# Second expert's gate and up projections moved ahead of the denominators, with new PSUM bank assignments and a reordered VectorE loop

A Trainium2 kernel in raw Bass, reviewed for correctness before it was run.

## The reference

~~~python
import numpy as np
import jax
import jax.numpy as jnp
def _softmax(x, axis=-1):
    return jax.nn.softmax(x, axis=axis)
def _gelu(x):
    return jax.nn.gelu(x, approximate=True)
def _silu(x):
    return jax.nn.silu(x)
def _sigmoid(x):
    return jax.nn.sigmoid(x)
def _layernorm(x, axis=-1, eps=1e-05):
    m = jnp.mean(x, axis=axis, keepdims=True)
    v = jnp.var(x, axis=axis, keepdims=True)
    return (x - m) / jnp.sqrt(v + eps)
def _scatter_add(tgt, idx, src, axis=0):
    return tgt.at[idx].add(src)
def _segment_sum(src, seg, n):
    return jax.ops.segment_sum(src, seg, n)
kernel_name = 'mk_prb_d1_jaxref_r4_00393f'
def setup_inputs(seed: int=0):
    np.random.seed(seed)
    _w = jnp.asarray
    def _L0_attn_setup():
        import jax, jax.numpy as jnp
        import numpy as np
        NUM_HEADS = 16
        EPS = 1e-05
        key = jax.random.key(seed)
        k1, k2, k3 = jax.random.split(key, 3)
        b, n, d = (2, 512, 256)
        x = jax.random.normal(k1, (b, n, d), dtype=jnp.float32)
        wqkv = jax.random.normal(k2, (d, 3 * d), dtype=jnp.float32) * (1.0 / np.sqrt(d))
        wo = jax.random.normal(k3, (d, d), dtype=jnp.float32) * (1.0 / np.sqrt(d))
        return {'x': x, 'wqkv': wqkv, 'wo': wo}
    _L0_attn_in = _L0_attn_setup()
    def _L0_ffn_setup():
        import jax, jax.numpy as jnp
        import numpy as np
        from jax import lax
        H = 256
        E = 8
        E_MLP = E - 4
        TOP_K = 2
        I = 128
        KC = 4
        SHARED_SCALE = 1.0
        key = jax.random.key(seed)
        ks = jax.random.split(key, 8)
        B, S = (4, 1024)
        s_h = 1.0 / np.sqrt(H)
        s_i = 1.0 / np.sqrt(I)
        return {'hidden_states': jax.random.normal(ks[0], (B, S, H), dtype=jnp.float32), 'Wr': jax.random.normal(ks[1], (H, E), dtype=jnp.float32) * s_h, 'router_bias': jnp.zeros((E,), dtype=jnp.float32), 'Wg': jax.random.normal(ks[2], (E_MLP, H, I), dtype=jnp.float32) * s_h, 'Wu': jax.random.normal(ks[3], (E_MLP, H, I), dtype=jnp.float32) * s_h, 'Wd': jax.random.normal(ks[4], (E_MLP, I, H), dtype=jnp.float32) * s_i, 'conv_w': jax.random.normal(ks[5], (KC, 1, H), dtype=jnp.float32) * (1.0 / np.sqrt(KC)), 'conv_b': jnp.zeros((H,), dtype=jnp.float32)}
    _L0_ffn_in = _L0_ffn_setup()
    _d = {'L0_attn_x': _L0_attn_in['x'], 'L0_attn_wqkv': _L0_attn_in['wqkv'], 'L0_attn_wo': _L0_attn_in['wo'], 'L0_ffn_Wr': _L0_ffn_in['Wr'], 'L0_ffn_router_bias': _L0_ffn_in['router_bias'], 'L0_ffn_Wg': _L0_ffn_in['Wg'], 'L0_ffn_Wu': _L0_ffn_in['Wu'], 'L0_ffn_Wd': _L0_ffn_in['Wd'], 'L0_ffn_conv_w': _L0_ffn_in['conv_w'], 'L0_ffn_conv_b': _L0_ffn_in['conv_b']}
    _x0 = _d['L0_attn_x']
    _d['L0_attn_x'] = jax.random.normal(jax.random.fold_in(jax.random.key(seed), 1), (8, 2048, 256), dtype=_x0.dtype)
    del _x0
    return _d
def reference(L0_attn_x, L0_attn_wqkv, L0_attn_wo, L0_ffn_Wr, L0_ffn_router_bias, L0_ffn_Wg, L0_ffn_Wu, L0_ffn_Wd, L0_ffn_conv_w, L0_ffn_conv_b):
    def _L0_attn_ref(x, wqkv, wo):
        import jax, jax.numpy as jnp
        import numpy as np
        NUM_HEADS = 16
        EPS = 1e-05
        b, n, d = x.shape
        h = NUM_HEADS
        hd = d // h
        qkv = x @ wqkv
        q, k, v = jnp.split(qkv, 3, axis=-1)
        q = jax.nn.relu(q)
        k = jax.nn.relu(k)
        split_heads = lambda t: t.reshape(b, n, h, hd).transpose(0, 2, 1, 3)
        q, k, v = (split_heads(q), split_heads(k), split_heads(v))
        kv = jnp.cumsum(k[..., :, None] * v[..., None, :], axis=2)
        num = jnp.einsum('bhnd,bhnde->bhne', q, kv)
        k_sum = jnp.cumsum(k, axis=2)
        den = jnp.einsum('bhnd,bhnd->bhn', q, k_sum)[..., None] + EPS
        y = num / den
        y = y.transpose(0, 2, 1, 3).reshape(b, n, d)
        return y @ wo
    def _L0_ffn_ref(hidden_states, Wr, router_bias, Wg, Wu, Wd, conv_w, conv_b):
        import jax, jax.numpy as jnp
        import numpy as np
        from jax import lax
        H = 256
        E = 8
        E_MLP = E - 4
        TOP_K = 2
        I = 128
        KC = 4
        SHARED_SCALE = 1.0
        B, S, Hd = hidden_states.shape
        T = B * S
        x = hidden_states.reshape(T, Hd)
        scores = jax.nn.sigmoid(x @ Wr)
        _, idx = lax.top_k(scores + router_bias, TOP_K)
        w = jnp.take_along_axis(scores, idx, axis=-1)
        w = w / (jnp.sum(w, axis=-1, keepdims=True) + 1e-09)
        cw = jnp.zeros((T, E), dtype=x.dtype).at[jnp.arange(T)[:, None], idx].add(w)
        g = jnp.einsum('th,ehi->tei', x, Wg)
        u = jnp.einsum('th,ehi->tei', x, Wu)
        hid = jax.nn.silu(g) * u
        mlp_out = jnp.einsum('tei,eih->teh', hid, Wd)
        routed = jnp.einsum('te,teh->th', cw[:, :E_MLP], mlp_out)
        routed = routed + cw[:, E_MLP:E_MLP + 1] * x
        routed = routed + cw[:, E_MLP + 2:E_MLP + 3] * x
        routed = routed + cw[:, E_MLP + 3:E_MLP + 4] * jax.nn.relu(x)
        routed = routed.reshape(B, S, Hd)
        shared = lax.conv_general_dilated(hidden_states, conv_w, window_strides=(1,), padding=[(KC - 1, 0)], dimension_numbers=('NHC', 'HIO', 'NHC'), feature_group_count=Hd) + conv_b
        return routed + SHARED_SCALE * shared
    x = L0_attn_x
    xn = _layernorm(x, axis=-1)
    x = x + _L0_attn_ref(xn, L0_attn_wqkv, L0_attn_wo) + _L0_ffn_ref(xn, L0_ffn_Wr, L0_ffn_router_bias, L0_ffn_Wg, L0_ffn_Wu, L0_ffn_Wd, L0_ffn_conv_w, L0_ffn_conv_b)
    return x
_drawn_inputs = setup_inputs
def setup_inputs(seed=0):
    import zlib
    import numpy as np
    out = dict(_drawn_inputs(seed))
    spreads = {'L0_ffn_router_bias': (0.0, 0.1), 'L0_ffn_conv_b': (0.0, 0.1)}
    factors = {}
    for name, (base, spread) in spreads.items():
        noise = np.random.default_rng([zlib.crc32(name.encode()), seed]).standard_normal(out[name].shape)
        drawn = base * np.exp(spread * noise) if base else spread * noise
        out[name] = jnp.asarray(drawn.astype(out[name].dtype))
    for name, factor in factors.items():
        out[name] = (out[name] * factor).astype(out[name].dtype)
    return out
~~~

## The kernel before

This version passed the check below.

~~~python
from contextlib import ExitStack
import concourse.bass as bass
from concourse import mybir
F32 = mybir.dt.float32
F32R = mybir.dt.float32r
U32 = mybir.dt.uint32
ALU = mybir.AluOpType
ACT = mybir.ActivationFunctionType
AX = mybir.AxisListType
P = 128
def layer_kernel(nc, x, wqkv, wo, w_router, router_bias, w_gate, w_up, w_down, conv_w, conv_b,
                 tables, expert_rows, out):
    n_seq, seq_len, D = x.shape
    E, _, I = w_gate.shape
    NR = w_router.shape[1]
    HD = 16
    C = D // P
    T = 4
    BT = T * P
    BPS = seq_len // BT
    TAPS = conv_w.shape[2]
    HALO = TAPS - 1
    EPS_LN, EPS_DEN, EPS_W = 1e-5, 1e-5, 1e-9
    VW = D + NR
    PAIRS = D // (2 * HD)
    PPG = PAIRS // C
    assert I == P and E == T and D == C * P and PPG == 4 and BPS == 4
    x_v = x.rearrange("s (b t p) c -> (s b) p t c", p=P, t=T)
    out_v = out.rearrange("s (b t p) c -> (s b) p t c", p=P, t=T)
    with ExitStack() as ctx:
        def sb(name, shape, dt=F32):
            return ctx.enter_context(nc.sbuf_tensor(name, shape, dt))
        def bank(name):
            return ctx.enter_context(nc.psum_tensor(name, [P, BT], F32))
        def sem(name):
            return ctx.enter_context(nc.semaphore(name))
        wqk_h, wqk_l = sb("wqk_h", [P, C, 2 * D], F32R), sb("wqk_l", [P, C, 2 * D], F32R)
        wvr_h, wvr_l = sb("wvr_h", [P, C, VW], F32R), sb("wvr_l", [P, C, VW], F32R)
        wgu_h, wgu_l = sb("wgu_h", [P, 2, E, C, I], F32R), sb("wgu_l", [P, 2, E, C, I], F32R)
        wd_h, wd_l = sb("wd_h", [P, E, D], F32R), sb("wd_l", [P, E, D], F32R)
        wo_h, wo_l = sb("wo_h", [P, C, D], F32R), sb("wo_l", [P, C, D], F32R)
        conv_ws = sb("conv_ws", [P, C, TAPS])
        conv_bs = sb("conv_bs", [P, C])
        bias_s = sb("bias_s", [P, NR])
        tables_s = sb("tables_s", [P, 3 * P + 2 + T * NR])
        ident_s = tables_s[:, 0:P]
        causal_s = tables_s[:, P:2 * P]
        same_head_s = tables_s[:, 2 * P:3 * P]
        parity_s = tables_s[:, 3 * P:3 * P + 2]
        iota_s = tables_s[:, 3 * P + 2:].rearrange("p (t n) -> p t n", t=T)
        sel = sb("sel", [2 * E, E, P], F32R)
        zeros = sb("zeros", [P, BT])
        half = sb("half", [P, T])
        spare = sb("spare", [P, 1])
        x_t = sb("x_t", [P, 2, T, D])
        xn = sb("xn", [P, T, D])
        stats = sb("stats", [P, T, 6])
        mv = sb("mv", [P, T, 2])
        negm = sb("negm", [P, T])
        vare = sb("vare", [P, T])
        rstd = sb("rstd", [P, T])
        xT = sb("xT", [P, C, HALO + BT])
        xh, xl = sb("xh", [P, C, BT], F32R), sb("xl", [P, C, BT], F32R)
        kT = sb("kT", [P, C, BT])
        kh, kl = sb("kh", [P, C, BT], F32R), sb("kl", [P, C, BT], F32R)
        qT = sb("qT", [P, C, BT])
        qh, ql = sb("qh", [P, C, 2, BT], F32R), sb("ql", [P, C, 2, BT], F32R)
        ksum = sb("ksum", [P, 2, C, BT])
        qks = sb("qks", [P, C, BT])
        den = sb("den", [P, C, BT])
        rden = sb("rden", [P, 2, C, P])
        vp = sb("vp", [P, T, PAIRS, 3, HD])
        score = sb("score", [P, T, NR])
        scoreb = sb("scoreb", [P, T, NR])
        top = sb("top", [P, T, 8])
        topi = sb("topi", [P, T, 8], U32)
        hot = sb("hot", [P, 2, T, NR])
        picked = sb("picked", [P, T, NR])
        wsum = sb("wsum", [P, 3, T])
        cw = sb("cw", [P, T, NR])
        c46 = sb("c46", [P, T, 1])
        cws = sb("cws", [P, T, 2 * E], F32R)
        cwT = sb("cwT", [2 * E, BT], F32R)
        sm = sb("sm", [P, 2, 2 * PAIRS, P])
        ktok = sb("ktok", [P, D])
        state = sb("state", [P, D])
        state_bd = sb("state_bd", [P, D])
        yT = sb("yT", [P, C, BT])
        yh, yl = sb("yh", [P, C, BT], F32R), sb("yl", [P, C, BT], F32R)
        sg = sb("sg", [P, 2, BT])
        gu = sb("gu", [P, BT])
        hid = sb("hid", [P, E, BT])
        hh, hl = sb("hh", [P, E, BT], F32R), sb("hl", [P, E, BT], F32R)
        cT = sb("cT", [P, 2, C, BT])
        same = qks[:, :, :].rearrange("p c n -> p (c n)").rearrange("p (t d) -> p t d", t=T)
        st_qkv = hid[:, :, :].rearrange("p e n -> p (e n)")[:, 0:C * 3 * D].rearrange("p (c n) -> p c n", c=C)
        st_g = sm[:, 0, 0:8, :].rearrange("p h n -> p (h n)").rearrange("p (e c i) -> p e c i", e=E, c=C)
        st_u = sm[:, 0, 8:16, :].rearrange("p h n -> p (h n)").rearrange("p (e c i) -> p e c i", e=E, c=C)
        st_d = yT[:, :, :].rearrange("p c n -> p (c n)").rearrange("p (e n) -> p e n", e=E)
        st_o = ksum[:, 0, 0, :].rearrange("p (c n) -> p c n", c=C)
        st_r = ksum[:, 0, 1, 0:C * NR].rearrange("p (c n) -> p c n", c=C)
        st_sel = ksum[0:2 * E, 1, 0, 0:E * P].rearrange("p (e n) -> p e n", e=E)
        R = [bank(f"ring{k}") for k in range(3)]
        SB = [bank(f"scores{k}") for k in range(2)]
        NUM, TR, ST = bank("num"), bank("turned"), bank("state_add")
        VB = R + [TR]
        KB, QB = [NUM, ST], SB
        XB = [R[0], R[1]]
        tables_in = sem("tables_in")
        qkv_in = sem("qkv_in")
        expert_in = sem("expert_in")
        out_in = sem("out_in")
        small_in = sem("small_in")
        w_split = sem("w_split")
        w_hi = sem("w_hi")
        set_up = sem("set_up")
        x_in = [sem("x_in0"), sem("x_in1")]
        stored = [sem("stored0"), sem("stored1")]
        s_stats = sem("s_stats")
        s_rstd = sem("s_rstd")
        s_xn = sem("s_xn")
        s_xtr = sem("s_xtr")
        s_xT = sem("s_xT")
        s_halo = sem("s_halo")
        s_xh = sem("s_xh")
        s_xl = sem("s_xl")
        s_kp = sem("s_kp")
        s_kT = sem("s_kT")
        s_kh = sem("s_kh")
        s_kl = sem("s_kl")
        s_qp = sem("s_qp")
        s_qT = sem("s_qT")
        s_qh = sem("s_qh")
        s_ql = sem("s_ql")
        s_vp = sem("s_vp")
        s_v = sem("s_v")
        s_sig = sem("s_sig")
        s_cw = sem("s_cw")
        s_cws = sem("s_cws")
        s_cwtr = sem("s_cwtr")
        s_cwT = sem("s_cwT")
        s_qks = sem("s_qks")
        s_denp = sem("s_denp")
        s_den = sem("s_den")
        s_rden = sem("s_rden")
        s_gp = sem("s_gp")
        s_sg = sem("s_sg")
        s_up = sem("s_up")
        s_gu = sem("s_gu")
        s_cwp = sem("s_cwp")
        s_hid = sem("s_hid")
        s_hh = sem("s_hh")
        s_hl = sem("s_hl")
        s_s = sem("s_s")
        s_sm = sem("s_sm")
        s_ktr = sem("s_ktr")
        s_ktok = sem("s_ktok")
        s_num = sem("s_num")
        s_y = sem("s_y")
        s_yh = sem("s_yh")
        s_yl = sem("s_yl")
        s_st = sem("s_st")
        s_state = sem("s_state")
        s_bd = sem("s_bd")
        s_conv = sem("s_conv")
        s_base1 = sem("s_base1")
        s_same = sem("s_same")
        s_relu7 = sem("s_relu7")
        s_base2 = sem("s_base2")
        s_op = sem("s_op")
        s_out = sem("s_out")
        s_own = sem("s_own")
        N_BATCH = n_seq * BPS
        def rounds(engine, body):
            with engine.Fori(0, n_seq - 1) as s:
                for j in range(BPS):
                    body(s, j, BPS)
            for j in range(BPS):
                body(n_seq - 1, j, BPS - 1 - j)
        def at(s, j, per, k):
            return s * (BPS * per) + (j * per + k)
        SPLITS = [(qkv_in, 3, wvr_h[:, :, 0:D], wvr_l[:, :, 0:D], st_qkv[:, :, 2 * D:3 * D])]
        SPLITS += [(qkv_in, 3, wvr_h[:, :, D:VW], wvr_l[:, :, D:VW], st_r)]
        SPLITS += [(qkv_in, 3, wqk_h[:, c, :], wqk_l[:, c, :], st_qkv[:, c, 0:2 * D]) for c in range(C)]
        EARLY = len(SPLITS)
        SPLITS += [(expert_in, 5, wgu_h[:, 0], wgu_l[:, 0], st_g), (expert_in, 5, wgu_h[:, 1], wgu_l[:, 1], st_u)]
        SPLITS += [(out_in, 2, wd_h[:, :, :], wd_l[:, :, :], st_d), (out_in, 2, wo_h[:, :, :], wo_l[:, :, :], st_o)]
        N_SPLITS = len(SPLITS)
        OWN_SETUP = 2 + (TAPS - 1)
        OWN_BATCH = 1 + 11 + 2 + (TAPS - 1)
        def settled(engine):
            engine.wait_ge(set_up, 3)
        block = ctx.enter_context(nc.Block())
        @block.sync
        def _(sp):
            sp.dma_start(x_t[:, 0], x_v[0]).then_inc(x_in[0], 16)
            sp.dma_start(tables_s[:, :], tables).then_inc(tables_in, 16)
            sp.dma_start(st_r, w_router.rearrange("(c p) n -> p c n", p=P)).then_inc(qkv_in, 16)
            for c in range(C):
                sp.dma_start(st_qkv[:, c, :], wqkv[c * P:(c + 1) * P, :]).then_inc(qkv_in, 16)
            sp.dma_start(conv_ws[:, :, :], conv_w).then_inc(small_in, 16)
            sp.dma_start(conv_bs[:, :], conv_b).then_inc(small_in, 16)
            sp.dma_start(bias_s[:, :], router_bias).then_inc(small_in, 16)
            for src, dst in ((w_gate, st_g), (w_up, st_u)):
                for c in range(C):
                    sp.dma_start(dst[:, :, c, :], src[:, c * P:(c + 1) * P, :].rearrange("e p i -> p e i")
                                 ).then_inc(expert_in, 16)
            sp.dma_start(st_sel, expert_rows).then_inc(expert_in, 16)
            sp.dma_start(st_d, w_down.rearrange("e p n -> p e n")).then_inc(out_in, 16)
            sp.dma_start(st_o, wo.rearrange("(c p) n -> p c n", p=P)).then_inc(out_in, 16)
            sp.dma_start(x_t[:, 1], x_v[1]).then_inc(x_in[1], 16)
            def batch(s, j, left):
                b = s * BPS + j
                sp.wait_ge(s_out, at(s, j, T, 2 * T))
                sp.dma_start(out_v[b], x_t[:, j % 2]).then_inc(stored[j % 2], 16)
                if left < 2:
                    return
                sp.wait_ge(stored[j % 2], s * (BPS // 2 * 16) + (j // 2 + 1) * 16)
                sp.dma_start(x_t[:, j % 2], x_v[b + 2]).then_inc(x_in[j % 2], 16)
            rounds(sp, batch)
            for p in range(2):
                sp.wait_ge(stored[p], N_BATCH // 2 * 16)
        @block.tensor
        def _(pe):
            mm = nc.tensor.matmul
            def turn_xn(s, j, k):
                pe.wait_ge(s_xn, at(s, j, 1, k + 1))
                for c in range(C):
                    if k and c == 0:
                        pe.wait_ge(s_sg, at(s, j, T, T))
                    elif k:
                        pe.wait_ge(s_gu, at(s, j, T, T))
                    for t in range(T):
                        ins = nc.tensor.transpose(XB[c][:, t * P:(t + 1) * P], xn[:, t, c * P:(c + 1) * P],
                                                  ident_s[:, :])
                    ins.then_inc(s_xtr, 1)
            def product(dst, pairs, first=True, final=True):
                passes = [q for lh, ll, rh, rl in pairs for q in ((lh, rl), (lh, rh), (ll, rh))]
                for n, (lhs, rhs) in enumerate(passes):
                    ins = mm(dst, lhs, rhs, start=first and n == 0, stop=final and n == len(passes) - 1,
                             skip_group_check=not first)
                return ins
            def batch(s, j, left):
                last = left == 0
                pe.wait_ge(s_xh, at(s, j, C, C))
                pe.wait_ge(s_xl, at(s, j, C, C))
                def project(dst, h, l, col):
                    return product(dst, [(h[:, c, col:col + P], l[:, c, col:col + P], xh[:, c, :], xl[:, c, :])
                                         for c in range(C)])
                for t in range(T):
                    if t < 3:
                        pe.wait_ge(s_out, at(s, j, T, 2 + t))
                    ts = slice(t * P, (t + 1) * P)
                    product(VB[t][:, 0:VW], [(xh[:, c, ts], xl[:, c, ts], wvr_h[:, c, :], wvr_l[:, c, :])
                                                for c in range(C)]).then_inc(s_vp, 1)
                for g in range(C):
                    project(KB[g][:, :], wqk_h, wqk_l, D + g * P).then_inc(s_kp, 1)
                for g in range(C):
                    project(QB[g][:, :], wqk_h, wqk_l, g * P).then_inc(s_qp, 1)
                def scores(t, fs):
                    if t or fs[0]:
                        pe.wait_ge(s_sm, at(s, j, 16, 4 * t + fs[0]))
                    ts = slice(t * P, (t + 1) * P)
                    for g in range(C):
                        for n, (k, q) in enumerate(((kh, ql), (kh, qh), (kl, qh))):
                            for f in fs:
                                rows = slice(32 * f, 32 * f + 32)
                                ins = mm(SB[f % 2][:, g * 2 * P:(g + 1) * 2 * P], k[rows, g, ts], q[rows, g, :, ts],
                                         start=n == 0, stop=n == 2)
                    ins.then_inc(s_s, 1)
                def gate(t, u):
                    product(R[u][:, :], [((wgu_h[:, u, t, c, :]), wgu_l[:, u, t, c, :], xh[:, c, :], xl[:, c, :])
                                         for c in range(C)]).then_inc(s_up if u else s_gp, 1)
                def denominator(g):
                    pe.wait_ge(s_qks, at(s, j, C, g + 1))
                    pe.wait_ge(s_kT, at(s, j, C, g + 1))
                    mm(KB[g][:, :], same_head_s[:, :], qks[:, g, :], start=True, stop=True).then_inc(s_denp, 1)
                def numerators(t):
                    ts = slice(t * P, (t + 1) * P)
                    if t:
                        pe.wait_ge(s_y, at(s, j, T, t))
                    else:
                        pe.wait_ge(s_den, at(s, j, C, C))
                    first_tile = j == 0 and t == 0
                    if not first_tile:
                        pe.wait_ge(s_bd, at(s, j, T, t))
                    for g in range(C):
                        gs = slice(g * P, (g + 1) * P)
                        if not first_tile:
                            mm(NUM[:, gs], state_bd[:, gs], qT[:, g, ts], start=True, stop=False)
                        pe.wait_ge(s_sm, at(s, j, 16, 4 * t + 4))
                        for par in range(2):
                            for m in range(PPG):
                                pair = g * PPG + m
                                window = vp[:, t, pair, par:par + 2, :].rearrange("p a d -> p (a d)")
                                ins = mm(NUM[32 * m:32 * m + 32, gs], window, sm[:, t % 2, 2 * pair + par, :],
                                         start=first_tile and par == 0, stop=par == 1)
                    ins.then_inc(s_num, 1)
                    pe.wait_ge(s_ktok, at(s, j, T, t + 1))
                    if t:
                        pe.wait_ge(s_state, at(s, j, T, t))
                    for g in range(C):
                        gs = slice(g * P, (g + 1) * P)
                        ins = mm(ST[:, gs], ktok[:, gs], vp[:, t, g * PPG:(g + 1) * PPG, 0:3:2, :],
                                 start=True, stop=True)
                    ins.then_inc(s_st, 1)
                def small(t):
                    if t == 0:
                        pe.wait_ge(s_cwT, at(s, j, 1, 1))
                    else:
                        pe.wait_ge(s_ktok, at(s, j, T, t))
                    ts = slice(t * P, (t + 1) * P)
                    for g in range(C):
                        ins = nc.tensor.transpose(TR[:, g * P:(g + 1) * P], kT[:, g, ts], ident_s[:, :])
                    ins.then_inc(s_ktr, 1)
                    if t == 0:
                        pe.wait_ge(s_sig, at(s, j, T, 3))
                    else:
                        pe.wait_ge(s_hid, at(s, j, T, t))
                    mm(R[2][:, :], sel[:, t, :], cwT[:, :], start=True, stop=True).then_inc(s_cwp, 1)
                pe.wait_ge(w_split, N_SPLITS)
                pe.wait_ge(set_up, 4)
                pe.wait_ge(s_sig, at(s, j, T, 1))
                gate(0, 0)
                pe.wait_ge(s_sig, at(s, j, T, 2))
                gate(0, 1)
                pe.wait_ge(s_cws, at(s, j, 1, 1))
                for t in range(T):
                    ins = nc.tensor.transpose(TR[0:2 * E, t * P:(t + 1) * P], cws[:, t, :].bitcast(F32), ident_s[:, :])
                ins.then_inc(s_cwtr, 1)
                pe.wait_ge(s_kl, at(s, j, C, C))
                pe.wait_ge(s_ql, at(s, j, C, C))
                for t in range(T):
                    scores(t, (0, 1))
                    if t == 0:
                        for g in range(C):
                            denominator(g)
                        small(t)
                    else:
                        numerators(t - 1)
                        pe.wait_ge(s_gu, at(s, j, T, t))
                        gate(t, 1)
                    scores(t, (2, 3))
                    if t > 0:
                        small(t)
                    if t < T - 1:
                        pe.wait_ge(s_sg, at(s, j, T, t + 1))
                        gate(t + 1, 0)
                    elif not last:
                        turn_xn(s, j, 1)
                numerators(T - 1)
                for t in range(T):
                    ts = slice(t * P, (t + 1) * P)
                    bank_o = R[(t + 2) % 3]
                    if t == 0:
                        pe.wait_ge(s_hid, at(s, j, T, T))
                        pe.wait_ge(s_conv, at(s, j, 1, 1))
                    elif t == 1:
                        if last:
                            pe.wait_ge(s_sg, at(s, j, T, T))
                        else:
                            pe.wait_ge(s_xT, at(s, j, C, C + 1))
                    elif t == 2:
                        if last:
                            pe.wait_ge(s_gu, at(s, j, T, T))
                        else:
                            pe.wait_ge(s_xT, at(s, j, C, 2 * C))
                    else:
                        pe.wait_ge(s_out, at(s, j, T, T + 1))
                    for c in range(C):
                        mm(bank_o[:, c * P:(c + 1) * P], cT[:, j % 2, c, ts], ident_s[:, :], is_transpose=True,
                           start=c == 0, stop=False, skip_group_check=True)
                    pe.wait_ge(s_yh, at(s, j, T, t + 1))
                    pe.wait_ge(s_yl, at(s, j, T, t + 1))
                    product(bank_o[:, 0:D], [(yh[:, c, ts], yl[:, c, ts], wo_h[:, c, :], wo_l[:, c, :])
                                             for c in range(C)], first=False, final=False)
                    for e in range(E):
                        if t == 0:
                            pe.wait_ge(s_hh, at(s, j, T, e + 1))
                            pe.wait_ge(s_hl, at(s, j, T, e + 1))
                        ins = product(bank_o[:, 0:D], [(hh[:, e, ts], hl[:, e, ts], wd_h[:, e, :], wd_l[:, e, :])],
                                      first=False, final=e == E - 1)
                    ins.then_inc(s_op, 1)
            pe.wait_ge(tables_in, 16)
            turn_xn(0, 0, 0)
            pe.wait_ge(w_split, EARLY)
            rounds(pe, batch)
        @block.scalar
        def _(act):
            copy = lambda o, i: nc.scalar.activation(o, i, ACT.Copy)
            def high_weights(splits):
                for loaded, n, hi, _, src in splits:
                    act.wait_ge(loaded, 16 * n)
                    copy(hi, src).then_inc(w_hi, 1)
            def fill_xT(s, j, k):
                if k:
                    act.wait_ge(s_conv, at(s, j, 1, 1))
                if k and j < BPS - 1:
                    act.activation(xT[:, :, 0:HALO], xT[:, :, BT:BT + HALO], ACT.Copy).then_inc(s_halo, 1)
                else:
                    act.activation(xT[:, :, 0:HALO], zeros[:, 0:C * HALO].rearrange("p (c h) -> p c h", c=C),
                                   ACT.Copy).then_inc(s_halo, 1)
                act.wait_ge(s_halo, at(s, j, 1, k + 1))
                for c in range(C):
                    act.wait_ge(s_xtr, at(s, j, C, k * C + c + 1))
                    copy(xT[:, c, HALO:HALO + BT], XB[c][:, :]).then_inc(s_xT, 1)
            def batch(s, j, left):
                last = left == 0
                def high_y(t):
                    act.wait_ge(s_y, at(s, j, T, t + 1))
                    ts = slice(t * P, (t + 1) * P)
                    copy(yh[:, :, ts], yT[:, :, ts]).then_inc(s_yh, 1)
                for t in range(T):
                    act.wait_ge(s_vp, at(s, j, T, t + 1))
                    copy(vp[:, t, :, 0:3:2, :],
                         VB[t][:, 0:D].rearrange("p (a b d) -> p a b d", a=PAIRS, b=2)).then_inc(s_v, 1)
                    act.activation(score[:, t, :], VB[t][:, D:VW], ACT.Sigmoid).then_inc(s_sig, 1)
                for g in range(C):
                    act.wait_ge(s_kp, at(s, j, C, g + 1))
                    act.activation(kT[:, g, :], KB[g][:, :], ACT.Relu).then_inc(s_kT, 1)
                    act.wait_ge(s_kT, at(s, j, C, g + 1))
                    copy(kh[:, g, :], kT[:, g, :]).then_inc(s_kh, 1)
                for g in range(C):
                    act.wait_ge(s_qp, at(s, j, C, g + 1))
                    act.activation(qT[:, g, :], QB[g][:, :], ACT.Relu).then_inc(s_qT, 1)
                    act.wait_ge(s_qT, at(s, j, C, g + 1))
                    for par in range(2):
                        ins = act.activation(qh[:, g, par, :], qT[:, g, :], ACT.Copy, scale=parity_s[:, par:par + 1])
                    ins.then_inc(s_qh, 1)
                for t in range(T):
                    act.wait_ge(s_gp, at(s, j, T, t + 1))
                    act.activation(sg[:, t % 2, :], R[0][:, :], ACT.Silu).then_inc(s_sg, 1)
                    if t == 0:
                        act.wait_ge(s_cwtr, at(s, j, 1, 1))
                        copy(cwT[:, :], TR[0:2 * E, :]).then_inc(s_cwT, 1)
                        for g in range(C):
                            act.wait_ge(s_denp, at(s, j, C, g + 1))
                            act.activation(den[:, g, :], KB[g][:, :], ACT.Copy, bias=EPS_DEN).then_inc(s_den, 1)
                    act.wait_ge(s_ktr, at(s, j, T, t + 1))
                    copy(ktok[:, :], TR[:, 0:D]).then_inc(s_ktok, 1)
                    if t:
                        high_y(t - 1)
                    act.wait_ge(s_hid, at(s, j, T, t + 1))
                    copy(hh[:, t, :], hid[:, t, :]).then_inc(s_hh, 1)
                    if t == 0:
                        act.wait_ge(s_cw, at(s, j, 1, 1))
                        for tt in range(T):
                            ins = act.activation(same[:, tt, :], xn[:, tt, :], ACT.Copy, scale=c46[:, tt, :])
                        ins.then_inc(s_same, 1)
                    if t == 1:
                        act.wait_ge(s_same, at(s, j, 1, 1))
                        for tt in range(T):
                            ins = act.activation(xn[:, tt, :], xn[:, tt, :], ACT.Relu, scale=cw[:, tt, NR - 1:NR])
                        ins.then_inc(s_relu7, 1)
                if not last:
                    fill_xT(s, j, 1)
                high_y(T - 1)
            high_weights(SPLITS[:EARLY])
            act.wait_ge(set_up, 3)
            fill_xT(0, 0, 0)
            high_weights(SPLITS[EARLY:])
            copy(sel[:, :, :], st_sel).then_inc(set_up, 1)
            act.wait_ge(small_in, 16 * 3)
            act.wait_ge(tables_in, 16)
            rounds(act, batch)
        @block.gpsimd
        def _(pool):
            pool.memset(zeros[:, :], 0.0).then_inc(set_up, 1)
            pool.memset(half[:, :], -0.5).then_inc(set_up, 1)
            pool.memset(vp[:, :, :, :, :], 0.0).then_inc(set_up, 1)
            def normalise(s, j, k):
                pool.wait_ge(s_stats, at(s, j, 1, k + 1))
                pool.tensor_tensor(rstd[:, :], vare[:, :], half[:, :], ALU.pow).then_inc(s_rstd, 1)
                settled(pool)
                pool.wait_ge(s_rstd, at(s, j, 1, k + 1))
                for t in range(T):
                    ins = pool.tensor_scalar(xn[:, t, :], x_t[:, (j + k) % 2, t, :], negm[:, t:t + 1],
                                             rstd[:, t:t + 1], ALU.add, ALU.mult)
                ins.then_inc(s_xn, 1)
            def low_x(s, j, k):
                for c in range(C):
                    pool.wait_ge(s_xh, at(s, j, C, k * C + c + 1))
                    pool.tensor_tensor(xl[:, c, :], xT[:, c, HALO:HALO + BT], xh[:, c, :].bitcast(F32),
                                       ALU.subtract).then_inc(s_xl, 1)
            def batch(s, j, left):
                last = left == 0
                xb = x_t[:, j % 2, :, :]
                for g in range(C):
                    pool.wait_ge(s_kh, at(s, j, C, g + 1))
                    pool.tensor_tensor(kl[:, g, :], kT[:, g, :], kh[:, g, :].bitcast(F32),
                                       ALU.subtract).then_inc(s_kl, 1)
                def keep_blocks(t):
                    pool.wait_ge(s_state, at(s, j, T, t + 1))
                    for g in range(C):
                        gs = slice(g * P, (g + 1) * P)
                        ins = pool.tensor_tensor(state_bd[:, gs], state[:, gs], same_head_s[:, :], ALU.mult)
                    ins.then_inc(s_bd, 1)
                def low_y(t):
                    ts = slice(t * P, (t + 1) * P)
                    pool.wait_ge(s_yh, at(s, j, T, t + 1))
                    pool.tensor_tensor(yl[:, :, ts], yT[:, :, ts], yh[:, :, ts].bitcast(F32),
                                       ALU.subtract).then_inc(s_yl, 1)
                for t in range(T):
                    if t:
                        keep_blocks(t - 1)
                        low_y(t - 1)
                    pool.wait_ge(s_hh, at(s, j, T, t + 1))
                    pool.tensor_tensor(hl[:, t, :], hid[:, t, :], hh[:, t, :].bitcast(F32),
                                       ALU.subtract).then_inc(s_hl, 1)
                    if t == 0:
                        pool.wait_ge(s_same, at(s, j, 1, 1))
                        pool.tensor_tensor(xb, xb, same[:, :, :], ALU.add).then_inc(s_base1, 1)
                    if t == 1:
                        pool.wait_ge(s_base1, at(s, j, 1, 1))
                        pool.wait_ge(s_relu7, at(s, j, 1, 1))
                        pool.tensor_tensor(xb, xb, xn[:, :, :], ALU.add).then_inc(s_base2, 1)
                    if t == 1 and not last:
                        pool.wait_ge(s_base2, at(s, j, 1, 1))
                        normalise(s, j, 1)
                low_y(T - 1)
                if not last:
                    low_x(s, j, 1)
                    keep_blocks(T - 1)
            pool.wait_ge(set_up, 3)
            normalise(0, 0, 0)
            low_x(0, 0, 0)
            pool.wait_ge(tables_in, 16)
            rounds(pool, batch)
        @block.vector
        def _(dve):
            def statistics(s, j, k):
                p = (j + k) % 2
                dve.wait_ge(x_in[p], s * (BPS // 2 * 16) + ((j + k) // 2 + 1) * 16)
                for t in range(T):
                    ins = dve.bn_stats(stats[:, t, :], x_t[:, p, t, :])
                own(ins, s, j, apart=True)
                for t in range(T):
                    ins = dve.bn_aggr(mv[:, t, :], stats[:, t, :])
                own(ins, s, j)
                dve.tensor_scalar(negm[:, :], mv[:, :, 0], -1.0, None, ALU.mult)
                dve.tensor_scalar(vare[:, :], mv[:, :, 1], EPS_LN, None, ALU.add).then_inc(s_stats, 1)
            count = {"setup": 0, "batch": 0, "in_batch": False}
            def own(ins, s, j, apart=False):
                ins.then_inc(s_own, 1)
                if not count["in_batch"]:
                    count["setup"] += 1
                    dve.wait_ge(s_own, count["setup"])
                    return
                count["batch"] += 1
                dve.wait_ge(s_own, s * (BPS * OWN_BATCH) + (j * OWN_BATCH + count["batch"] + OWN_SETUP))
                if apart:
                    dve.memset(spare[:, :], 0.0)
            def high_x(s, j, k):
                for c in range(C):
                    dve.wait_ge(s_xT, at(s, j, C, k * C + c + 1))
                    dve.tensor_copy(xh[:, c, :], xT[:, c, HALO:HALO + BT]).then_inc(s_xh, 1)
            def router(s, j):
                dve.wait_ge(s_sig, at(s, j, T, T))
                bias_b = bias_s[:, :].unsqueeze(1).to_broadcast([P, T, NR])
                own(dve.tensor_tensor(scoreb[:, :, :], score[:, :, :], bias_b, ALU.add), s, j, apart=True)
                for t in range(T):
                    ins = dve.max(top[:, t, :], scoreb[:, t, :])
                own(ins, s, j, apart=True)
                for t in range(T):
                    ins = dve.max_index(topi[:, t, :], top[:, t, :], scoreb[:, t, :])
                own(ins, s, j)
                for n in range(2):
                    ins = dve.tensor_tensor(hot[:, n, :, :], iota_s[:, :, :],
                                            topi[:, :, n:n + 1].to_broadcast([P, T, NR]), ALU.is_equal)
                own(ins, s, j)
                own(dve.tensor_tensor(hot[:, 0, :, :], hot[:, 0, :, :], hot[:, 1, :, :], ALU.add), s, j)
                own(dve.tensor_tensor(picked[:, :, :], hot[:, 0, :, :], score[:, :, :], ALU.mult), s, j)
                own(dve.tensor_reduce(wsum[:, 0, :], picked[:, :, :], AX.X, ALU.add), s, j)
                own(dve.tensor_scalar(wsum[:, 1, :], wsum[:, 0, :], EPS_W, None, ALU.add), s, j)
                own(dve.reciprocal(wsum[:, 2, :], wsum[:, 1, :]), s, j)
                own(dve.tensor_tensor(cw[:, :, :], picked[:, :, :],
                                      wsum[:, 2, :].unsqueeze(2).to_broadcast([P, T, NR]), ALU.mult), s, j)
                own(dve.tensor_copy(cws[:, :, 0:E], cw[:, :, 0:E]), s, j)
                dve.tensor_tensor(cws[:, :, E:2 * E], cw[:, :, 0:E], cws[:, :, 0:E].bitcast(F32),
                                  ALU.subtract).then_inc(s_cws, 1)
                dve.tensor_tensor(c46[:, :, :], cw[:, :, E:E + 1], cw[:, :, E + 2:E + 3], ALU.add).then_inc(s_cw, 1)
            def conv_tap(s, j, k, tap):
                for c in range(C):
                    src, dst = xT[:, c, tap:tap + BT], cT[:, (j + k) % 2, c, :]
                    if tap == 0:
                        ins = dve.tensor_scalar(dst, src, conv_ws[:, c, 0:1], conv_bs[:, c:c + 1], ALU.mult, ALU.add)
                    else:
                        ins = dve.scalar_tensor_tensor(out=dst, in0=src, scalar=conv_ws[:, c, tap:tap + 1],
                                                       in1=dst, op0=ALU.mult, op1=ALU.add)
                if tap < TAPS - 1:
                    own(ins, s, j)
                else:
                    ins.then_inc(s_conv, 1)
            def batch(s, j, left):
                last = left == 0
                count["batch"], count["in_batch"] = 0, True
                router(s, j)
                for g in range(C):
                    dve.wait_ge(s_kT, at(s, j, C, g + 1))
                    before = ksum[:, (j + 1) % 2, g, BT - 1:BT] if j else 0.0
                    ins = dve.tensor_tensor_scan(ksum[:, j % 2, g, :], kT[:, g, :], zeros[:, :], before,
                                                 ALU.add, ALU.add)
                own(ins, s, j)
                for g in range(C):
                    dve.wait_ge(s_qh, at(s, j, C, g + 1))
                    for par in range(2):
                        ins = dve.scalar_tensor_tensor(out=ql[:, g, par, :], in0=qT[:, g, :],
                                                       scalar=parity_s[:, par:par + 1],
                                                       in1=qh[:, g, par, :].bitcast(F32),
                                                       op0=ALU.mult, op1=ALU.subtract)
                    ins.then_inc(s_ql, 1)
                for g in range(C):
                    dve.tensor_tensor(qks[:, g, :], qT[:, g, :], ksum[:, j % 2, g, :], ALU.mult).then_inc(s_qks, 1)
                def mask(t, f):
                    dve.wait_ge(s_s, at(s, j, 8, 2 * t + f // 2 + 1))
                    heads = sm[:, t % 2, :, :].rearrange("p (g m a) n -> p g m (a n)", g=C, a=2)[:, :, f, :]
                    dve.tensor_tensor(heads.rearrange("p g (a n) -> p g a n", a=2),
                                      SB[f % 2][:, :].rearrange("p (g a n) -> p g a n", g=C, a=2),
                                      causal_s[:, :].unsqueeze(1).unsqueeze(1).to_broadcast([P, C, 2, P]),
                                      ALU.mult).then_inc(s_sm, 1)
                def gate_up(t):
                    dve.wait_ge(s_sg, at(s, j, T, t + 1))
                    dve.wait_ge(s_up, at(s, j, T, t + 1))
                    dve.tensor_tensor(gu[:, :], R[1][:, :], sg[:, t % 2, :], ALU.mult).then_inc(s_gu, 1)
                def invert(t):
                    dve.wait_ge(s_den, at(s, j, C, C))
                    dve.reciprocal(rden[:, t % 2], den[:, :, t * P:(t + 1) * P]).then_inc(s_rden, 1)
                def attend(t):
                    ts = slice(t * P, (t + 1) * P)
                    dve.wait_ge(s_rden, at(s, j, T, t + 1))
                    dve.wait_ge(s_num, at(s, j, T, t + 1))
                    dve.tensor_tensor(yT[:, :, ts], NUM[:, 0:D].rearrange("p (g n) -> p g n", g=C), rden[:, t % 2],
                                      ALU.mult).then_inc(s_y, 1)
                    dve.wait_ge(s_st, at(s, j, T, t + 1))
                    if j == 0 and t == 0:
                        dve.tensor_copy(state[:, :], ST[:, 0:D]).then_inc(s_state, 1)
                    else:
                        dve.tensor_tensor(state[:, :], ST[:, 0:D], state[:, :], ALU.add).then_inc(s_state, 1)
                for t in range(T):
                    if t == 0:
                        gate_up(t)
                    mask(t, 0)
                    mask(t, 1)
                    if t > 0:
                        invert(t)
                        attend(t - 1)
                        gate_up(t)
                    mask(t, 2)
                    mask(t, 3)
                    dve.wait_ge(s_gu, at(s, j, T, t + 1))
                    dve.wait_ge(s_cwp, at(s, j, T, t + 1))
                    dve.tensor_tensor(hid[:, t, :], R[2][:, :], gu[:, :], ALU.mult).then_inc(s_hid, 1)
                    if t == 0:
                        invert(t)
                    if t == 1 and not last:
                        statistics(s, j, 1)
                attend(T - 1)
                if not last:
                    high_x(s, j, 1)
                dve.wait_ge(s_base2, at(s, j, 1, 1))
                for t in range(T):
                    dve.wait_ge(s_op, at(s, j, T, t + 1))
                    xb = x_t[:, j % 2, t, :]
                    dve.tensor_tensor(xb, R[(t + 2) % 3][:, 0:D], xb, ALU.add).then_inc(s_out, 1)
                    if not last:
                        conv_tap(s, j, 1, t)
                if not last:
                    assert count["batch"] == OWN_BATCH, count
            def low_weights(first, stop):
                for n in range(first, stop):
                    _, _, hi, lo, src = SPLITS[n]
                    dve.wait_ge(w_hi, n + 1)
                    dve.tensor_tensor(lo, src, hi.bitcast(F32), ALU.subtract).then_inc(w_split, 1)
            statistics(0, 0, 0)
            for n in range(T):
                dve.memset(gu[:, n:n + 1], 0.0).then_inc(s_out, 1)
            low_weights(0, EARLY)
            high_x(0, 0, 0)
            low_weights(EARLY, N_SPLITS)
            dve.wait_ge(small_in, 16 * 3)
            dve.wait_ge(tables_in, 16)
            dve.wait_ge(set_up, 4)
            for tap in range(TAPS):
                conv_tap(0, 0, 0, tap)
            rounds(dve, batch)
_INS = ["L0_attn_x", "L0_attn_wqkv", "L0_attn_wo", "L0_ffn_Wr", "L0_ffn_router_bias", "L0_ffn_Wg", "L0_ffn_Wu",
        "L0_ffn_Wd", "L0_ffn_conv_w", "L0_ffn_conv_b"]
def _constants():
    import numpy as np
    f = np.float32
    p = np.arange(128)
    ident = (p[:, None] == p[None, :]).astype(f)
    causal = (p[:, None] <= p[None, :]).astype(f)
    same_head = (p[:, None] // 16 == p[None, :] // 16).astype(f)
    parity = np.stack([(p // 16) % 2 == 0, (p // 16) % 2 == 1], 1).astype(f)
    rows = np.zeros((8, 4, 128), f)
    for e in range(4):
        rows[e, e] = rows[4 + e, e] = 1.0
    iota = np.broadcast_to(np.tile(np.arange(8, dtype=f), 4), (128, 32))
    return {"tables": np.concatenate([ident, causal, same_head, parity, iota], 1), "expert_rows": rows}
def kernel(**inputs):
    import numpy as _np
    import concourse.bacc as _bacc
    from concourse import mybir as _mybir
    from concourse.bass_utils import run_bass_kernel_spmd as _run
    nc = _bacc.Bacc("TRN2", target_bir_lowering=False, num_devices=1)
    arrays, args = {}, []
    given = {name: inputs[name] for name in _INS}
    given["L0_ffn_conv_w"] = _np.asarray(given["L0_ffn_conv_w"])[:, 0, :].T.reshape(2, 128, 4).transpose(1, 0, 2)
    given["L0_ffn_conv_b"] = _np.asarray(given["L0_ffn_conv_b"]).reshape(2, 128).T
    given["L0_ffn_router_bias"] = _np.broadcast_to(_np.asarray(given["L0_ffn_router_bias"]), (128, 8))
    given.update(_constants())
    for name, a in given.items():
        a = _np.ascontiguousarray(a)
        arrays[f"in_{name}_dram"] = a
        args.append(nc.dram_tensor(f"in_{name}_dram", a.shape, _mybir.dt.from_np(a.dtype), kind="ExternalInput").ap())
    shape = tuple(inputs["L0_attn_x"].shape)
    args.append(nc.dram_tensor("out_0_dram", shape, _mybir.dt.float32, kind="ExternalOutput").ap())
    layer_kernel(nc, *args)
    r = _run(nc, [arrays], core_ids=[0])
    return r.results[0]["out_0_dram"]
~~~

## The change

The change fills a TensorE gap early in each batch by running expert 1's gate and up products before the attention denominators. Gate 1 uses the `NUM` bank once K has been evacuated from it. The denominators move to `R[0]` and `ST`, tracked by `GB` and `DB`. ScalarE takes both early SiLUs together and copies `ktok` before `den`. VectorE computes `gate_up(1)` right after the first `hid`, and folds the denominator reciprocal into `attend`.

~~~diff
--- before.py
+++ after.py
@@ -104,8 +104,10 @@
         SB = [bank(f"scores{k}") for k in range(2)]
         NUM, TR, ST = bank("num"), bank("turned"), bank("state_add")
         VB = R + [TR]
         KB, QB = [NUM, ST], SB
+        GB = [R[0], NUM, R[0], R[0]]
+        DB = [R[0], ST]
         XB = [R[0], R[1]]
         tables_in = sem("tables_in")
         qkv_in = sem("qkv_in")
         expert_in = sem("expert_in")
@@ -268,20 +270,21 @@
                                 ins = mm(SB[f % 2][:, g * 2 * P:(g + 1) * 2 * P], k[rows, g, ts], q[rows, g, :, ts],
                                          start=n == 0, stop=n == 2)
                     ins.then_inc(s_s, 1)
                 def gate(t, u):
-                    product(R[u][:, :], [((wgu_h[:, u, t, c, :]), wgu_l[:, u, t, c, :], xh[:, c, :], xl[:, c, :])
+                    product((R[1] if u else GB[t])[:, :], [((wgu_h[:, u, t, c, :]), wgu_l[:, u, t, c, :], xh[:, c, :], xl[:, c, :])
                                          for c in range(C)]).then_inc(s_up if u else s_gp, 1)
                 def denominator(g):
                     pe.wait_ge(s_qks, at(s, j, C, g + 1))
-                    pe.wait_ge(s_kT, at(s, j, C, g + 1))
-                    mm(KB[g][:, :], same_head_s[:, :], qks[:, g, :], start=True, stop=True).then_inc(s_denp, 1)
+                    if g == 0:
+                        pe.wait_ge(s_sg, at(s, j, T, 1))
+                    mm(DB[g][:, :], same_head_s[:, :], qks[:, g, :], start=True, stop=True).then_inc(s_denp, 1)
                 def numerators(t):
                     ts = slice(t * P, (t + 1) * P)
                     if t:
                         pe.wait_ge(s_y, at(s, j, T, t))
                     else:
-                        pe.wait_ge(s_den, at(s, j, C, C))
+                        pe.wait_ge(s_sg, at(s, j, T, 2))
                     first_tile = j == 0 and t == 0
                     if not first_tile:
                         pe.wait_ge(s_bd, at(s, j, T, t))
                     for g in range(C):
@@ -298,8 +301,10 @@
                     ins.then_inc(s_num, 1)
                     pe.wait_ge(s_ktok, at(s, j, T, t + 1))
                     if t:
                         pe.wait_ge(s_state, at(s, j, T, t))
+                    else:
+                        pe.wait_ge(s_den, at(s, j, C, C))
                     for g in range(C):
                         gs = slice(g * P, (g + 1) * P)
                         ins = mm(ST[:, gs], ktok[:, gs], vp[:, t, g * PPG:(g + 1) * PPG, 0:3:2, :],
                                  start=True, stop=True)
@@ -323,8 +328,10 @@
                 pe.wait_ge(s_sig, at(s, j, T, 1))
                 gate(0, 0)
                 pe.wait_ge(s_sig, at(s, j, T, 2))
                 gate(0, 1)
+                pe.wait_ge(s_kT, at(s, j, C, 1))
+                gate(1, 0)
                 pe.wait_ge(s_cws, at(s, j, 1, 1))
                 for t in range(T):
                     ins = nc.tensor.transpose(TR[0:2 * E, t * P:(t + 1) * P], cws[:, t, :].bitcast(F32), ident_s[:, :])
                 ins.then_inc(s_cwtr, 1)
@@ -332,20 +339,27 @@
                 pe.wait_ge(s_ql, at(s, j, C, C))
                 for t in range(T):
                     scores(t, (0, 1))
                     if t == 0:
-                        for g in range(C):
-                            denominator(g)
+                        pe.wait_ge(s_gu, at(s, j, T, 1))
+                        gate(1, 1)
                         small(t)
                     else:
                         numerators(t - 1)
+                    if t > 1:
                         pe.wait_ge(s_gu, at(s, j, T, t))
                         gate(t, 1)
                     scores(t, (2, 3))
                     if t > 0:
                         small(t)
-                    if t < T - 1:
-                        pe.wait_ge(s_sg, at(s, j, T, t + 1))
+                    if t == 0:
+                        for g in range(C):
+                            denominator(g)
+                    elif t < T - 1:
+                        if t == 1:
+                            pe.wait_ge(s_den, at(s, j, C, 1))
+                        else:
+                            pe.wait_ge(s_sg, at(s, j, T, t + 1))
                         gate(t + 1, 0)
                     elif not last:
                         turn_xn(s, j, 1)
                 numerators(T - 1)
@@ -405,8 +419,11 @@
                     act.wait_ge(s_xtr, at(s, j, C, k * C + c + 1))
                     copy(xT[:, c, HALO:HALO + BT], XB[c][:, :]).then_inc(s_xT, 1)
             def batch(s, j, left):
                 last = left == 0
+                def silu(t):
+                    act.wait_ge(s_gp, at(s, j, T, t + 1))
+                    act.activation(sg[:, t % 2, :], GB[t][:, :], ACT.Silu).then_inc(s_sg, 1)
                 def high_y(t):
                     act.wait_ge(s_y, at(s, j, T, t + 1))
                     ts = slice(t * P, (t + 1) * P)
                     copy(yh[:, :, ts], yT[:, :, ts]).then_inc(s_yh, 1)
@@ -427,18 +444,20 @@
                     for par in range(2):
                         ins = act.activation(qh[:, g, par, :], qT[:, g, :], ACT.Copy, scale=parity_s[:, par:par + 1])
                     ins.then_inc(s_qh, 1)
                 for t in range(T):
-                    act.wait_ge(s_gp, at(s, j, T, t + 1))
-                    act.activation(sg[:, t % 2, :], R[0][:, :], ACT.Silu).then_inc(s_sg, 1)
-                    if t == 0:
+                    if t != 1:
+                        silu(t)
+                    if t == 0:
+                        silu(1)
                         act.wait_ge(s_cwtr, at(s, j, 1, 1))
                         copy(cwT[:, :], TR[0:2 * E, :]).then_inc(s_cwT, 1)
+                    act.wait_ge(s_ktr, at(s, j, T, t + 1))
+                    copy(ktok[:, :], TR[:, 0:D]).then_inc(s_ktok, 1)
+                    if t == 0:
                         for g in range(C):
                             act.wait_ge(s_denp, at(s, j, C, g + 1))
-                            act.activation(den[:, g, :], KB[g][:, :], ACT.Copy, bias=EPS_DEN).then_inc(s_den, 1)
-                    act.wait_ge(s_ktr, at(s, j, T, t + 1))
-                    copy(ktok[:, :], TR[:, 0:D]).then_inc(s_ktok, 1)
+                            act.activation(den[:, g, :], DB[g][:, :], ACT.Copy, bias=EPS_DEN).then_inc(s_den, 1)
                     if t:
                         high_y(t - 1)
                     act.wait_ge(s_hid, at(s, j, T, t + 1))
                     copy(hh[:, t, :], hid[:, t, :]).then_inc(s_hh, 1)
@@ -621,13 +640,13 @@
                 def gate_up(t):
                     dve.wait_ge(s_sg, at(s, j, T, t + 1))
                     dve.wait_ge(s_up, at(s, j, T, t + 1))
                     dve.tensor_tensor(gu[:, :], R[1][:, :], sg[:, t % 2, :], ALU.mult).then_inc(s_gu, 1)
-                def invert(t):
-                    dve.wait_ge(s_den, at(s, j, C, C))
-                    dve.reciprocal(rden[:, t % 2], den[:, :, t * P:(t + 1) * P]).then_inc(s_rden, 1)
                 def attend(t):
                     ts = slice(t * P, (t + 1) * P)
+                    if t == 0:
+                        dve.wait_ge(s_den, at(s, j, C, C))
+                    dve.reciprocal(rden[:, t % 2], den[:, :, ts]).then_inc(s_rden, 1)
                     dve.wait_ge(s_rden, at(s, j, T, t + 1))
                     dve.wait_ge(s_num, at(s, j, T, t + 1))
                     dve.tensor_tensor(yT[:, :, ts], NUM[:, 0:D].rearrange("p (g n) -> p g n", g=C), rden[:, t % 2],
                                       ALU.mult).then_inc(s_y, 1)
@@ -635,24 +654,23 @@
                     if j == 0 and t == 0:
                         dve.tensor_copy(state[:, :], ST[:, 0:D]).then_inc(s_state, 1)
                     else:
                         dve.tensor_tensor(state[:, :], ST[:, 0:D], state[:, :], ALU.add).then_inc(s_state, 1)
-                for t in range(T):
-                    if t == 0:
-                        gate_up(t)
+                gate_up(0)
+                for t in range(T):
                     mask(t, 0)
                     mask(t, 1)
                     if t > 0:
-                        invert(t)
                         attend(t - 1)
+                    if t > 1:
                         gate_up(t)
                     mask(t, 2)
                     mask(t, 3)
                     dve.wait_ge(s_gu, at(s, j, T, t + 1))
                     dve.wait_ge(s_cwp, at(s, j, T, t + 1))
                     dve.tensor_tensor(hid[:, t, :], R[2][:, :], gu[:, :], ALU.mult).then_inc(s_hid, 1)
                     if t == 0:
-                        invert(t)
+                        gate_up(1)
                     if t == 1 and not last:
                         statistics(s, j, 1)
                 attend(T - 1)
                 if not last:
~~~

## The check

The check is the build for the chip, then a run in the instruction-level simulator with its race detector on. The run must end, and the outputs must be finite and agree with the reference within bounds. The ways it can end:

A. it passes
B. a data race: two accesses to the same memory (SBUF, PSUM or DRAM) that nothing orders, a PSUM bank conflict among them
C. a semaphore race: a wait that different increments can meet, or an increment or clear that is not ordered with a wait and can change what the wait sees
D. deadlock or hang: instructions wait on each other for ever, whether the build finds the cycle, the simulator stops, or the run times out
E. NaN or inf turns up in an output or on the way
F. wrong values: finite, but they differ from the reference by more than the check allows
G. a read of memory that was never written or still holds another tile's data, or an access out of bounds
H. the build refuses the kernel: no space, an operand or instruction that the hardware rules do not allow, or a check of the builder such as low-precision accumulation
I. the chip stops the program with an error

## The review, before the run

**PSUM banks, in PE order**
- `NUM`: the K projection is read by the ACT Relu. `pe.wait_ge(s_kT, at(s, j, C, 1))` precedes `gate(1, 0)`, and `silu(1)` raises `s_sg` to 2. `numerators(0)` waits for that 2, and later tiles wait for `s_y`. Safe.
- `R[0]`: gate 0 is read by `silu(0)`. `denominator(0)` waits for `s_sg` 1, and ACT's `den[:, 0]` raises `s_den` to 1. `gate(2, 0)` waits for that, `gate(3, 0)` waits for `s_sg` 3, and `turn_xn` waits for `s_sg` 4. Safe.
- `ST`: the direct `s_kT` wait is gone from `denominator`. However, `s_qks` follows the scan, which waited for `s_kT` 2 on DVE, and PE has also waited for `s_kl`. The state product now waits for `s_den` C. Safe.
- `R[1]`: `gate(1, 1)` waits for `s_gu` 1, `gate(2, 1)` for 2 and `gate(3, 1)` for 3. Safe.
- `TR` and `R[2]` keep their orders: `s_cws`, `s_cwT`, `s_ktok`, `s_sig` 3, `s_hid`.
- The early gate closes its accumulation group in `NUM` before the numerators restart the bank. The start flags are otherwise unchanged.

**Counts**
- Per batch, `s_gp`, `s_up`, `s_sg`, `s_gu` and `s_rden` still rise by 4, and `s_den` and `s_denp` by 2.
- The `s_own` count is untouched, so the `OWN_BATCH` assertion holds.

**Deadlock**
- PE needs `s_gu` 1 after `scores(0, (0, 1))`. DVE runs `gate_up(0)` before any mask, needing only `s_sg` 1 and `s_up` 1.
- ACT's `silu(1)` needs gate 1, which PE issues before waiting on `s_cws`.
- `ktok` precedes `den` on ACT, and `small(0)` precedes the denominators on PE. `numerators(0)` waits only on work already issued. No cycle found.

**SBUF reuse**
- `sg[0]`: `silu(2)` follows `gate(2, 0)`, which PE issues after waiting for `s_gu` 1. `sg[1]`: `silu(3)` follows PE's wait for `s_gu` 2.
- `rden[t % 2]`: two attends on the same half are separated by `s_sm`, then the PE scores, then `s_s`.
- `qks` as `same`: ACT writes it only after both `s_denp` increments.

**Least trusted place: `gu`, a single buffer, between `hid` 0 and `gate_up(1)`**

The DVE order is now `dve.tensor_tensor(hid[:, t, :], R[2][:, :], gu[:, :], ALU.mult)` followed at once by `gate_up(1)`, which writes all of `gu`. Its waits are `s_sg` 2 and `s_up` 2.

`s_sg` 2 comes from `silu(1)`, which ACT now issues before it waits for `s_hid` 1. `s_up` 2 comes from `gate(1, 1)`, which depends on `s_gu` 1, not on `s_hid`. Both can be met before `hid` 0 starts. No semaphore path orders the read of `gu` before the overwrite.

The old code had such a path. `hid` 0 raised `s_hid` to 1, ACT waited for it before `hh`, then ran `silu(1)`, and `gate_up(1)` waited for `s_sg` 2. Moving `silu(1)` forward cut that chain. Tiles 2 and 3 keep it, because `silu(2)` follows ACT's wait for `s_hid` 2.

The hazard is a write after a read on one in-order engine, so the values would probably survive. The Trainium skill's "VectorE: DVE Perf Modes" page says the drain between operations is no data-visibility fence, although its measurements concern reads after writes.

The kernel treats same-engine reuse as needing a wait elsewhere. ACT waits for its own `s_same` before overwriting `xn`. Pool waits for its own `s_base2` before `normalise` rewrites `xn`. ACT waits for `s_halo` before overwriting the halo's source. No unsynchronised same-engine overwrite was found in the earlier version, so its pass does not show that the detector tolerates one. A `dve.wait_ge(s_hid, at(s, j, T, 1))` before `gate_up(1)`, or two `gu` buffers, would close it.

**Numerics and shapes**: same products, operands and order within each sum. `den` is complete before the first reciprocal through `s_den` C.

A 0.36, B 0.54, C 0.02, D 0.03, E 0.01, F 0.02, G 0.01, H 0.01, I 0.00

Forecast: B

## The result

The version failed with a data race.

~~~text
RaceCondition: Single-core race (core 0)
WRITE(gu) without proper synchronization with prior op READ(gu) which is DVE instruction #68, but this WRITE is only synchronized with DVE instructions through #65.
Prior Instruction I-5408 : DVE TensorTensor wait:S[s_cwp]>=R[DVE_tmp_5387] out=[dt.float32@hid_set:[[2048, 128], [1, 512]]] in=[dt.float32@ring2_set:[[512, 128], [1, 512]], dt.float32@gu_set:[[512, 128], [1, 512]]] op=AluOpType.mult  update:S[s_hid]++1
Current Instruction I-5413 : DVE TensorTensor wait:S[s_up]>=R[DVE_tmp_5409] out=[dt.float32@gu_set:[[512, 128], [1, 512]]] in=[dt.float32@ring1_set:[[512, 128], [1, 512]], dt.float32@sg_set+512:[[1024, 128], [1, 512]]] op=AluOpType.mult  update:S[s_gu]++1
~~~

## The repair

A later version passed the same check. Against the failing version:

~~~diff
--- before.py
+++ after.py
@@ -661,15 +661,12 @@
                     mask(t, 1)
                     if t > 0:
                         attend(t - 1)
-                    if t > 1:
                         gate_up(t)
                     mask(t, 2)
                     mask(t, 3)
                     dve.wait_ge(s_gu, at(s, j, T, t + 1))
                     dve.wait_ge(s_cwp, at(s, j, T, t + 1))
                     dve.tensor_tensor(hid[:, t, :], R[2][:, :], gu[:, :], ALU.mult).then_inc(s_hid, 1)
-                    if t == 0:
-                        gate_up(1)
                     if t == 1 and not last:
                         statistics(s, j, 1)
                 attend(T - 1)
~~~

## Which parts matter

Each of these was run through the same check:

- only the part of the repair at lines 664 to 664 (from `if t > 1:`) of the failing version: failed with a data race, as before
- only the part of the repair at lines 671 to 672 (from `if t == 0:`) of the failing version: deadlocked ("DeadlockException: Deadlock detected! / simulate(): machine quiescent with 30 timeline(s) still parked — deadlock: /   core 0 I-4099: parked on SemWait { wait: SyncWait { sync_type: semaphore, id: 144, ant_name: Some("s_hid"), wait_mode: sem_ge_reg, wait_value: None, wait_reg: Some("Activation_tmp_4032") }, receive_overhead_ns: 8 }")

## Why

**The fault.** `gu` is a single buffer. In the DVE loop at t = 0 it is read by `dve.tensor_tensor(hid[:, t, :], R[2][:, :], gu[:, :], ALU.mult)`. The changed code then calls `gate_up(1)`, which overwrites all of `gu`. The tool's operands identify the pair. The prior instruction writes `hid_set` with no offset, so it is `hid[:, 0, :]`. The current one reads `sg_set+512`, the odd half of `sg`, which in that place is `gate_up(1)`.

`gate_up(1)` waits for `s_sg` 2 and `s_up` 2, and neither depends on `hid` 0:
- `s_sg` 2 comes from `silu(1)`, which ACT now runs straight after `silu(0)`, before its wait for `s_hid` 1.
- `s_up` 2 comes from `gate(1, 1)`, which PE issues after a wait for `s_gu` 1. That covers only `gate_up(0)`.

The watermark fits if only compute instructions are numbered. Counting back from `hid` 0 as #68, `mask(0, 3)` is #67, `mask(0, 2)` is #66 and `mask(0, 1)` is #65. `mask(0, 2)` and `mask(0, 3)` wait for `s_s` 2. The PE `scores(0, (2, 3))` that raises it had waited for `s_sm` 2, set by `mask(0, 1)`. So DVE knows of #65, and nothing tells it of #68.

The kernel before the change had two paths. ACT waited for `s_hid` 1 before `silu(1)`. Also, `invert(0)` came after `hid` 0, and `attend(0)` waited for its `s_rden` increment before `gate_up(1)`. The change cut both.

**The repair.** It moves one call, and both parts of the edit are needed. `gate_up(1)` now runs at t = 1 after `attend(0)`. There DVE issues the reciprocal, which raises `s_rden`, and then executes `dve.wait_ge(s_rden, at(s, j, T, t + 1))`. That reciprocal stands after `hid` 0 in DVE order, so waiting for it covers `hid` 0, given in-order completion. The word "through" in the message suggests the checker reasons this way. The early `silu(1)` and `gate(1, 1)` are unchanged, so the old `s_hid` path through ACT is not what returns. No other wait between `hid` 0 and the new place was found that depends on `hid` 0. This is a real ordering, not a way round the check.

**The parts.** With only `if t > 1:` removed, the call after `hid` 0 remains, and the race was reported as before. A second `gate_up(1)` is also added at t = 1, which would raise `s_gu` once too often per batch; the run shows only the race.

With only the call after `hid` 0 removed, `gate_up(1)` is never made, because t = 1 fails `if t > 1:`. In DVE order at t = 1 the wait for `s_gu` 2 stands before `hid` 1 and before `gate_up(2)`. Only DVE's own `gate_up` raises `s_gu` further, so DVE stops there. ACT's t = 1 wait for `s_hid` 2 then has no producer, which fits the printed park on `s_hid`. By the code, PE stops at its t = 2 wait for `s_gu` 2.

The `GB`, `DB`, `denominator` and `numerators` edits are untouched by the repair and are not named in the message.

**Not settled.** The wait value of the parked ACT instruction is not printed, and neither is the batch. A `dve.wait_ge(s_hid, at(s, j, T, 1))` before the early `gate_up(1)`, or two `gu` buffers, would keep the early call; both not run. Whether the repaired order keeps the speed the change aimed at is not shown.

## On a chip

Probably no harm, but this is not settled: the hazard is a write after a read between two neighbouring instructions of one in-order engine. The Trainium skill's page "VectorE: DVE Perf Modes" describes a drain between operations and reports stale data only for reads after writes, so it neither shows this order failing nor promises that it is safe.

## The review in hindsight

The review named the failing pair and the right letter. The deciding step was to take the two waits of `gate_up(1)` one by one: "Both can be met before `hid` 0 starts. No semaphore path orders the read of `gu` before the overwrite." The message reports that missing ordering. It then asked whether the checker tolerates same-engine overwrites, and answered from the kernel's own habit of waiting in such places, which was sound evidence.

One gap: it gave a single old path, through `s_hid`, ACT and `silu(1)`. The old code had another. `invert(0)` followed `hid` 0, and `attend(0)` waited for `s_rden` before `gate_up(1)`. That is the kind of path the repair uses, and folding `invert` into `attend` while moving `gate_up(1)` ahead of it removed it. The review's own remedies, a wait on `s_hid` or two `gu` buffers, were not run.

## What to carry to other kernels

When an instruction is moved earlier on its own engine, list the single buffers it overwrites and find the last read of each. Then check that one of the waits before its new place depends on that read; program order on one engine did not satisfy this checker. A wait that orders one pair may also be what orders another, so moving its producer forward on a second engine can keep the one and break the other, as the wait for `s_sg` 2 did here. When a call is moved, change both ends together: here half the move kept the race and the other half deadlocked.
